# A change to a kernel

A Trainium2 kernel in raw Bass. Each change is traced through the code before it is run; then its result is given, and at the end why.

## The inputs

From the reference program:

~~~python
kernel_name = 'mk_conv_attn_hybrid_d2_conv_nchw512_r4_4c7895'
~~~

The reference program's inputs, by name, type and shape:

~~~text
x: float32 [4, 128, 16, 16]
L0_conv_wq: float32 [16, 128]
L0_conv_bq: float32 [16]
L0_conv_wk: float32 [16, 128]
L0_conv_bk: float32 [16]
L0_conv_wv: float32 [128, 128]
L0_conv_bv: float32 [128]
L0_conv_gamma: float32 [1]
L1_attn_Wk: float32 [128, 128]
L1_attn_Wq: float32 [128, 128]
L1_attn_Wv: float32 [128, 128]
L1_ffn_gate_w: float32 [8, 128]
L1_ffn_w1: float32 [8, 512, 128]
L1_ffn_b1: float32 [8, 512]
L1_ffn_w2: float32 [8, 128, 512]
L1_ffn_b2: float32 [8, 128]
~~~

## The kernel

This version passes the check below. Parts that the changes do not touch are left out, as marked.

~~~python
import numpy as np
import concourse.bass as bass
from concourse import mybir
from concourse.alu_op_type import AluOpType as ALU
from contextlib import ExitStack
B, C, H, W = 4, 128, 16, 16
TOK = H * W
T = B * TOK
HALF = T // 2
NHALF = T // HALF
C8 = C // 8
QK = 32 + C8
HEADS, DK = 8, 16
E, HID = 8, 512
MT = HID // 128
W2N = 2
J = W // W2N
KQ, K4 = 4, 4
TILES = HALF // 128
EPS = 1e-5
GR, HR = 4, 4
BIG = 1e38
RSQRT_MAGIC = float(0x5F3759DF - (1 << 22))
ID0, AVG0, ONE0, MASK0, INDEX0, CONSTS = 0, 128, 256, 320, 323, 331
def hybrid_program(nc, x_in, x_kh_in_dram, convw, convb, bv, gamma, attw, gate, w1, w2, b1, b2, consts, out):
    f32, f32r, i32 = mybir.dt.float32, mybir.dt.float32r, mybir.dt.int32
    ACT = mybir.ActivationFunctionType
    AX = mybir.AxisListType
    scratch = nc.dram_tensor("attn_scratch", (KQ, 128, K4 * J * W), f32, kind="Internal").ap()
    comb_rows_dram = nc.dram_tensor("comb_rows", (NHALF, E, HALF), f32, kind="Internal").ap()
    with ExitStack() as ctx:
        def sb(name, shape, dt=f32):
            return ctx.enter_context(nc.sbuf_tensor(name, shape, dt))
        def sem(name):
            return ctx.enter_context(nc.semaphore(name))
        cst = sb("cst", [128, CONSTS])
        ident, avg = cst[:, ID0:ID0 + 128], cst[:, AVG0:AVG0 + 128]
        ones_par = cst[:, ONE0:ONE0 + 64].rearrange("p (g c) -> p g c", g=2)
        lo_mask, hi_mask, row16 = (cst[:, c:c + 1] for c in (MASK0, MASK0 + 1, MASK0 + 2))
        index = cst[:, INDEX0:INDEX0 + E]
        convw_sb = sb("convw_sb", [128, QK + C])
        convb_sb = sb("convb_sb", [QK, 2])
        bv_sb = sb("bv_sb", [128, C])
        gamma_sb = sb("gamma_sb", [128, 1])
        attw_sb = sb("attw_sb", [128, 5 * 128])
        gate_sb = sb("gate_sb", [128, E])
        b2_sb = sb("b2_sb", [128, E])
        b1_sb = sb("b1_sb", [128, E * MT])
        w1raw = [sb(f"w1raw{s}", [128, HID]) for s in range(2)]
        w1h = [sb(f"w1h{e}", [128, HID], f32r) for e in range(E)]
        w1l = [sb(f"w1l{e}", [128, HID], f32r) for e in range(E)]
        w2_sb = sb("w2_sb", [128, E, HID])
        x_sb = sb("x_sb", [128, T])
        t1 = sb("t1", [128, T])
        t2 = x_sb
        xn = sb("xn", [128, T])
        dev = sb("dev", [128, T])
        sq = sb("sq", [128, T])
        table = sb("table", [1, 1])
        room = sb("room", [128, 8192])
        combB = room[:, 0:4096].rearrange("p (e t) -> p e t", e=E)
        G = room[:, 4096:4096 + GR * HALF].rearrange("p (g t) -> p g t", g=GR)
        part = room[:, 6144:7168].rearrange("p (s t) -> p s t", s=2)
        A = room[:, 0:2048].rearrange("p (k j v) -> p k j v", k=W, j=J)
        S = room[:, 2048:4096].rearrange("p (q j k v) -> p q j k v", q=KQ, j=J, k=K4)
        AT = room[:, 4096:6144].rearrange("p (t n) -> p t n", t=2)
        vT = room[:, 6144:7168].rearrange("p (i c) -> p i c", c=C)
        x_kh = room[:, 7168:8192]
        cq = xn[0:C8, :]
        ck = dev[0:C8, :]
        nv, ny, na = (sb(n, [128, TILES]) for n in ("nv", "ny", "na"))
        cmax = sb("cmax", [128, KQ, J, K4])
        csum = sb("csum", [128, KQ, K4 * J])
        crcp = sb("crcp", [128, KQ, K4 * J])
        kh = [sb(f"kh{g}", [128, T], f32r) for g in range(2)]
        kl = [sb(f"kl{g}", [128, T], f32r) for g in range(2)]
        qh = [sb(f"qh{g}", [128, HALF], f32r) for g in range(2)]
        qs = [sb(f"qs{g}", [128, T], f32r) for g in range(2)]
        q1 = [sb(f"q1{g}", [128, T], f32r) for g in range(2)]
        vpad = sb("vpad", [128, T // 128, HEADS, 32])
# ... lines 81 to 88 left out
        g_gap, g_exp, g_sum, g_rcp = (sb(n, [128, TILES]) for n in ("g_gap", "g_exp", "g_sum", "g_rcp"))
        comb = sb("comb", [128, NHALF, TILES, E])
        combT = sb("combT", [E, T])
        x2h = sb("x2h", [128, T], f32r)
        x2l = sb("x2l", [128, T], f32r)
        PS = ctx.enter_context(nc.psum_tensor("PS", [128, 8, 512], f32))
        x_in_s = [sem(f"x_in{p}") for p in range(NHALF)]
        x_kh_in, bv_in = sem("x_kh_in"), sem("bv_in")
        convw_in, attw_in, cst_in = sem("convw_in"), sem("attw_in"), sem("cst_in")
        w1_in, w2_in = [sem(f"w1_in{s}") for s in range(2)], [sem(f"w2_in{s}") for s in range(2)]
        w1h_ready, w1l_ready = sem("w1h_ready"), sem("w1l_ready")
        proj_done, cq_ready, ck_ready = sem("proj_done"), sem("cq_ready"), sem("ck_ready")
        vT_done, vT_ready, energy_done = sem("vT_done"), sem("vT_ready"), sem("energy_done")
        cmax_ready, shifted, exp_ready = sem("cmax_ready"), sem("shifted"), sem("exp_ready")
        csum_ready, crcp_ready, A_ready = sem("csum_ready"), sem("crcp_ready"), sem("A_ready")
        A_out = [sem(f"A_out{i}") for i in range(KQ)]
        AT_in = [sem(f"AT_in{i}") for i in range(KQ)]
        conv_done, t1_ready = sem("conv_done"), sem("t1_ready")
        table_loaded = sem("table_loaded")
        mean_done, dev_ready, sq_ready = sem("mean_done"), sem("dev_ready"), sem("sq_ready")
        var_done, spread_done, rstd_ready, xn_ready = sem("var_done"), sem("spread_done"), sem("rstd_ready"), sem("xn_ready")
        qkv_done, hi_ready, lo_ready = sem("qkv_done"), sem("hi_ready"), sem("lo_ready")
        v_done, v_ready, vzero = sem("v_done"), sem("v_ready"), sem("vzero")
        raw_done, max_ready, q1_ready = sem("raw_done"), sem("max_ready"), sem("q1_ready")
        nmT_done, nmT_ready = sem("nmT_done"), sem("nmT_ready")
        score_done, prob_ready, paired, pv_done = sem("score_done"), sem("prob_ready"), sem("paired"), sem("pv_done")
# ... lines 115 to 122 left out
        block = ctx.enter_context(nc.Block())
        def cols(p):
            return slice(p * HALF, (p + 1) * HALF)
        RAW_SLOTS = [[(4, 5), (6, 7)], [(5,), (6,), (7,)]]
        SCORE_SLOTS = [[(0, 1), (2, 3)], [(4,), (5,), (6,)]]
        PV_BANK = [6, 7, 7, 7]
        SLOTS = [4 // len(RAW_SLOTS[p][0]) for p in range(NHALF)]
        def slots_before(p, n):
            return 4 * sum(SLOTS[:p]) + n * SLOTS[p]
        VISITS = NHALF * E
        LAG = 3
        STEPS = MT * VISITS
        EARLY = 4
        WEIGH_LAG = 8
        GATING_LAG = [0, 1]
        MEAN_BANK = [0, 4, 4, 4]
        VAR_BANK = [1, 5, 5, 5]
        QK_BANK = [0, 1, 2, 3]
        V_BANK = [4, 6]
        U_BANK, Y_BANK, GATE_BANK = (0, 1), (2, 3), 4
        GATING = [0, 32]
        RAW0, RAW_STEPS, SCORES, UNIT_STEPS, ATTEND_LAST, NORM = 1, 12, 14, 3, 24, 26
        G_LOGITS, G_ORDER, G_EXP, G_WEIGHTS, G_ROWS = 0, 1, 2, 2, 4
        COMB_AFTER = [3, 11]
        LAST_UNIT = 7
        def raw_slots(n):
            n -= RAW0
            if n < 0 or n >= RAW_STEPS:
                return []
            slots = TILES * SLOTS[1]
            return [(TILES + r // SLOTS[1], r % SLOTS[1])
                    for r in range(n * slots // RAW_STEPS, (n + 1) * slots // RAW_STEPS)]
        def scores_unit(n):
            u, rest = divmod(n - SCORES, UNIT_STEPS)
            return 4 + u if rest == 0 and 0 <= u < 4 else None
        def attend_unit(n):
            return LAST_UNIT if n == ATTEND_LAST else scores_unit(n - UNIT_STEPS) if n < ATTEND_LAST else None
        def weigh_visit(n):
            for k in range(VISITS):
                if n == MT * k + WEIGH_LAG + (GATING_LAG[k // E] if k % E == 0 else 0):
                    return k
            return None
        @block.sync
        def _(sp):
            for p in range(NHALF):
                sp.dma_start(x_sb[:, cols(p)], x_in[:, cols(p)]).then_inc(x_in_s[p], 16)
            sp.dma_start(x_kh[:, :], x_kh_in_dram).then_inc(x_kh_in, 16)
            sp.dma_start(attw_sb[:, :], attw).then_inc(attw_in, 16)
            def up_weights(e):
                if e >= 2:
                    sp.wait_ge(w1l_ready, e - 1)
                sp.dma_start(w1raw[e % 2][:, :], w1[:, e * HID:(e + 1) * HID]).then_inc(w1_in[e % 2], 16)
            def down_weights(n):
                half = slice(n * E // 2, (n + 1) * E // 2)
                sp.dma_start(w2_sb[:, half, :], w2[:, half, :]).then_inc(w2_in[n], 16)
            for e in range(2):
                up_weights(e)
            for q in range(KQ):
                sp.wait_ge(A_ready, q + 1)
                sp.dma_start(scratch[q], A[:, q * K4:(q + 1) * K4, :, :].rearrange("p k j v -> p (k j v)"))\
                    .then_inc(A_out[q], 16)
            for q in range(KQ):
                sp.wait_ge(A_out[q], 16)
                src = scratch[q].rearrange("(bw h) (k r) -> (h k) bw r", h=H, k=K4)
                dst = AT[64 * (q % 2):64 * (q % 2) + 64, q // 2, :].rearrange("p (bw r) -> p bw r", bw=2 * B)
                sp.dma_start(dst, src).then_inc(AT_in[q], 16)
            def comb_everywhere(p, part):
                if part == 0:
                    sp.wait_ge(combT_ready, p + 1)
                    sp.dma_start(comb_rows_dram[p], combT[:, cols(p)]).then_inc(comb_out, 16)
                    sp.wait_ge(comb_out, 16 * (p + 1))
                for e in range(E)[part * E // 2:(part + 1) * E // 2]:
                    if p:
                        sp.wait_ge(part_ready, e + 1)
                    sp.dma_start(combB[:, e, :], comb_rows_dram[p, e, :].partition_broadcast(128))\
                        .then_inc(combB_in[e], 16)
            for e in range(2, E):
                up_weights(e)
                if e % 2:
                    continue
                if e < 6:
                    down_weights(e // 2 - 1)
            for p in range(NHALF):
                comb_everywhere(p, 0)
                comb_everywhere(p, 1)
            for p in range(NHALF):
                sp.wait_ge(acc_done, E * (p + 1))
                sp.dma_start(out[:, cols(p)], t2[:, cols(p)]).then_inc(out_sent, 16)
            sp.wait_ge(out_sent, 16 * NHALF)
        @block.gpsimd
        def _(pool):
            nc.gpsimd.memset(vpad[:, :, :, :], 0.0).then_inc(vzero, 1)
            nc.gpsimd.memset(nmx[:, :, :, :], 0.0).then_inc(vzero, 1)
            for q in range(KQ):
                pool.wait_ge(crcp_ready, q + 1)
                a = A[:, q * K4:(q + 1) * K4, :, :].rearrange("p k j v -> p (k j) v")
                nc.gpsimd.tensor_tensor(a, a, crcp[:, q, :].unsqueeze(2).broadcast_to([128, K4 * J, W]), ALU.mult)\
                    .then_inc(A_ready, 1)
            def low_weights(e):
                pool.wait_ge(w1h_ready, e + 1)
                nc.gpsimd.tensor_tensor(w1l[e][:, :], w1raw[e % 2][:, :], w1h[e][:, :].bitcast(f32), ALU.subtract)\
                    .then_inc(w1l_ready, 1)
            def pair(u, s):
                p = u // 4
                w = len(SCORE_SLOTS[p][0])
                pool.wait_ge(prob_ready, slots_before(p, u % 4) + s + 1)
                if u >= 2:
                    pool.wait_ge(pv_done, u - 1)
                a = probs[:, u % 2, w * s:w * s + w, :, :]
                nc.gpsimd.tensor_tensor(pairs[:, u % 2, w * s:w * s + w, :], a[:, :, 0, :], a[:, :, 1, :], ALU.add)\
                    .then_inc(paired, 1)
            def accumulate(k, s, p):
                pool.wait_ge(part_ready, k + 1)
                if not (isinstance(k, int) and k == 0):
                    pool.wait_ge(acc_done, k)
                nc.gpsimd.tensor_tensor(t2[:, cols(p)], t2[:, cols(p)], part[:, s, :], ALU.add).then_inc(acc_done, 1)
            for e in range(E):
                low_weights(e)
            for u in range(4):
                for s in range(SLOTS[0]):
                    pair(u, s)
            for n in range(STEPS):
                if scores_unit(n):
                    for s in range(SLOTS[1]):
                        pair(scores_unit(n), s)
                if n >= WEIGH_LAG and n % MT == 0:
                    k = (n - WEIGH_LAG) // MT
                    accumulate(k, k % 2, k // E)
            for k in range(VISITS - WEIGH_LAG // MT, VISITS):
                accumulate(k, k % 2, 1)
        @block.scalar
        def _(act):
            act.dma_start(convw_sb[:, :], convw).then_inc(convw_in, 16)
            act.dma_start(convb_sb[:, :], convb).then_inc(convw_in, 16)
            act.dma_start(bv_sb[:, :], bv.partition_broadcast(128)).then_inc(bv_in, 16)
            act.dma_start(gamma_sb[:, :], gamma.partition_broadcast(128)).then_inc(bv_in, 16)
            act.dma_start(cst[:, :], consts).then_inc(cst_in, 16)
            act.dma_start(gate_sb[:, :], gate).then_inc(cst_in, 16)
            act.dma_start(b2_sb[:, :], b2).then_inc(cst_in, 16)
            act.dma_start(b1_sb[:, :], b1).then_inc(cst_in, 16)
            act.wait_ge(convw_in, 32)
            for p in range(NHALF):
                act.wait_ge(proj_done, p + 1)
                for b in range(2):
                    nc.scalar.activation(
                        cq[:, (2 * p + b) * TOK:(2 * p + b + 1) * TOK].rearrange("c (j w h) -> c h w j", j=J, w=W2N),
                        PS[0:C8, p, b * TOK:(b + 1) * TOK].rearrange("c (h w j) -> c h w j", h=H, w=W2N),
                        ACT.Identity, bias=convb_sb[0:C8, 0:1]).then_inc(cq_ready, 1)
            for q in range(KQ):
                act.wait_ge(shifted, q + 1)
                nc.scalar.activation(A[:, q * K4:(q + 1) * K4, :, :].rearrange("p k j v -> p j k v"), S[:, q],
                                     ACT.Exp).then_inc(exp_ready, 1)
            act.wait_ge(cst_in, 64)
            def load_table(function):
                nc.scalar.activation(table[0:1, 0:1], cst[0:1, 0:1], function).then_inc(table_loaded, 1)
            def norm_square(n):
                act.wait_ge(dev_ready, n + 1)
                nc.scalar.activation(sq[:, cols(n % 2)], dev[:, cols(n % 2)], ACT.Square).then_inc(sq_ready, 1)
            def high_weights(e):
                act.wait_ge(w1_in[e % 2], 16 * (e // 2 + 1))
                nc.scalar.activation(w1h[e][:, :], w1raw[e % 2][:, :], ACT.Copy).then_inc(w1h_ready, 1)
            def high_part(p, n):
                g = n % 2
                act.wait_ge(qkv_done, 4 * p + n + 1)
                if n < 2:
                    nc.scalar.activation(kh[g][:, cols(p)], PS[:, QK_BANK[n], :], ACT.Copy).then_inc(hi_ready, 1)
                else:
                    if p:
                        act.wait_ge(lo_ready, n + 1)
                    nc.scalar.activation(qh[g][:, :], PS[:, QK_BANK[n], :], ACT.Copy).then_inc(hi_ready, 1)
                    nc.scalar.activation(q1[g][:, cols(p)], PS[:, QK_BANK[n], :], ACT.Identity, scale=hi_mask,
                                         bias=row16).then_inc(q1_ready, 1)
            def exps(u, s):
                p = u // 4
                banks = SCORE_SLOTS[p][(SLOTS[p] * (u % 4) + s) % len(SCORE_SLOTS[p])]
                w = len(banks)
                act.wait_ge(score_done, slots_before(p, u % 4) + s + 1)
                if u >= 2:
                    act.wait_ge(pv_done, u - 1)
                nc.scalar.activation(probs[:, u % 2, w * s:w * s + w, :, :].rearrange("p a b c -> p (a b c)"),
                                     PS[:, banks[0]:banks[0] + w, :].rearrange("p a b -> p (a b)"), ACT.Exp,
                                     scale=DK ** -0.5).then_inc(prob_ready, 1)
            def gate_exp(p):
                act.wait_ge(gap_ready, p + 1)
                nc.scalar.activation(g_exp[:, :], g_gap[:, :], ACT.Exp).then_inc(gexp_ready, 1)
            def gelu(n):
                c = MT * (n // MT % E) + n % MT
                act.wait_ge(up_done, n + 1)
                if n >= GR:
                    act.wait_ge(down_done, n - GR + 1)
                nc.scalar.activation(G[:, n % GR, :], PS[:, U_BANK[n % 2], :], ACT.Gelu, bias=b1_sb[:, c:c + 1])\
                    .then_inc(gelu_done, 1)
# ... lines 315 to 332 left out
            for n in range(STEPS):
# ... lines 334 to 337 left out
                if n == NORM:
                    norm_square(3)
                for p in range(NHALF):
                    g = n - GATING[p]
                    if g == G_EXP:
                        gate_exp(p)
        @block.vector
        def _(dve):
            dve.wait_ge(convw_in, 32)
            for p in range(NHALF):
                dve.wait_ge(proj_done, p + 1)
                nc.vector.tensor_scalar(ck[:, cols(p)], PS[32:QK, p, :], convb_sb[32:QK, 1:2], None, ALU.add)\
                    .then_inc(ck_ready, 1)
            dve.wait_ge(bv_in, 32)
            for i in range(2):
                dve.wait_ge(vT_done, i + 1)
                nc.vector.tensor_tensor(vT[:, 4 * i:4 * i + 4, :],
                                        PS[:, 4 + i, :].rearrange("p (a c) -> p a c", c=C),
                                        bv_sb[:, :].unsqueeze(1).broadcast_to([128, 4, C]), ALU.add).then_inc(vT_ready, 1)
            def shift(q):
                e = PS[:, q, :].rearrange("p (j k v) -> p j k v", j=J, k=K4)
                dve.wait_ge(energy_done, q + 1)
                nc.vector.tensor_reduce(cmax[:, q], e, AX.X, ALU.max).then_inc(cmax_ready, 1)
                dve.wait_ge(cmax_ready, q + 1)
                nc.vector.tensor_tensor(S[:, q], e, cmax[:, q].unsqueeze(3).broadcast_to([128, J, K4, W]),
                                        ALU.subtract).then_inc(shifted, 1)
            def sums(q):
                dve.wait_ge(exp_ready, q + 1)
                nc.vector.tensor_reduce(csum[:, q], A[:, q * K4:(q + 1) * K4, :, :].rearrange("p k j v -> p (k j) v"),
                                        AX.X, ALU.add).then_inc(csum_ready, 1)
                dve.wait_ge(csum_ready, q + 1)
                nc.vector.reciprocal(crcp[:, q], csum[:, q]).then_inc(crcp_ready, 1)
            shift(0)
            for q in range(1, KQ):
                shift(q)
                sums(q - 1)
            sums(KQ - 1)
            dve.wait_ge(cst_in, 64)
            def conv_add(p):
                dve.wait_ge(conv_done, 2 * (p + 1))
                if p == 0:
                    for q in range(NHALF):
                        dve.wait_ge(x_in_s[q], 16)
                nc.vector.scalar_tensor_tensor(
                    t1[:, cols(p)].rearrange("p (b n) -> p b n", b=2), PS[:, 4 + 2 * p:6 + 2 * p, 0:TOK],
                    gamma_sb[:, 0:1], x_sb[:, cols(p)].rearrange("p (b n) -> p b n", b=2),
                    ALU.mult, ALU.add).then_inc(t1_ready, 1)
            steps = [0]
            def then(ins):
                steps[0] += 1
                ins.then_inc(gstep, 1)
                dve.wait_ge(gstep, steps[0])
            def norm_dev(n):
                src = (t1, t2)[n // 2]
                dve.wait_ge(mean_done, n + 1)
                nc.vector.tensor_tensor(dev[:, cols(n % 2)], src[:, cols(n % 2)], PS[:, MEAN_BANK[n], :],
                                        ALU.subtract).then_inc(dev_ready, 1)
# ... lines 395 to 406 left out
            def norm_out(n):
                dve.wait_ge(spread_done, n + 1)
                nc.vector.tensor_tensor(xn[:, cols(n % 2)], dev[:, cols(n % 2)], PS[:, VAR_BANK[n], :],
                                        ALU.mult).then_inc(xn_ready, 1)
            def low_part(p, n):
                g = n % 2
                dve.wait_ge(hi_ready, 4 * p + n + 1)
                if n < 2:
                    nc.vector.tensor_tensor(kl[g][:, cols(p)], PS[:, QK_BANK[n], :], kh[g][:, cols(p)].bitcast(f32),
                                            ALU.subtract).then_inc(lo_ready, 1)
                else:
                    dve.wait_ge(q1_ready, 2 * p + g + 1)
                    nc.vector.scalar_tensor_tensor(qs[g][:, cols(p)], qh[g][:, :].bitcast(f32), lo_mask,
                                                   PS[:, QK_BANK[n], :], ALU.mult, ALU.add).then_inc(lo_ready, 1)
            def values(p):
                dve.wait_ge(v_done, p + 1)
                dst = vpad[:, TILES * p:TILES * (p + 1), :, :].rearrange("p t h c -> p (t h c)")\
                    .rearrange("p (th r) -> p th r", r=64)
                src = PS[:, V_BANK[p], :].rearrange("p (th r) -> p th r", r=32)
                for par in range(2):
                    nc.vector.tensor_copy(dst[:, :, 48 * par:48 * par + DK], src[:, :, DK * par:DK * (par + 1)])\
                        .then_inc(v_ready, 1)
            def raw_max(t, s):
                p = t // TILES
                n = slots_before(p, t % TILES) + s
                banks = RAW_SLOTS[p][(n - slots_before(p, 0)) % len(RAW_SLOTS[p])]
                w = len(banks)
                dve.wait_ge(raw_done, n + 1)
                cols16 = nmx[:, :, t, :].rearrange("p g (j c) -> p j g c", c=32)[:, w * s:w * s + w, :, DK]
                nc.vector.tensor_reduce(cols16, PS[:, banks[0]:banks[0] + w, :].rearrange("p b (g m) -> p b g m", g=2),
                                        AX.X, ALU.max, negate=True).then_inc(max_ready, 1)
            def max_rows(p):
                for g in range(2):
                    dve.wait_ge(nmT_done, 2 * p + g + 1)
                    nc.vector.tensor_tensor(kl[g][:, cols(p)], kl[g][:, cols(p)].bitcast(f32), PS[:, 4 + g, :],
                                            ALU.add).then_inc(nmT_ready, 1)
            def attend(b):
                tok = slice(b * TOK, (b + 1) * TOK)
                dve.wait_ge(pv_done, 2 * (b + 1))
                nc.vector.reciprocal(att[:, b % 2, :], PS[:, PV_BANK[b], TOK:2 * TOK]).then_inc(rcp_ready, 1)
                dve.wait_ge(rcp_ready, b + 1)
                nc.vector.tensor_tensor(att[:, b % 2, :], PS[:, PV_BANK[b], 0:TOK], att[:, b % 2, :], ALU.mult)\
                    .then_inc(att_ready, 1)
                dve.wait_ge(att_ready, b + 1)
                nc.vector.tensor_tensor(t2[:, tok], t1[:, tok], att[:, b % 2, :], ALU.add).then_inc(t2_ready, 1)
            def split_x2(p):
                dve.wait_ge(xn_ready, NHALF + p + 1)
                nc.vector.tensor_copy(x2h[:, cols(p)], xn[:, cols(p)]).then_inc(x2h_ready, 1)
                dve.wait_ge(x2h_ready, p + 1)
                nc.vector.tensor_tensor(x2l[:, cols(p)], xn[:, cols(p)], x2h[:, cols(p)].bitcast(f32), ALU.subtract)\
                    .then_inc(x2l_ready, 1)
            def spread(v):
                return v.unsqueeze(2).broadcast_to([128, TILES, E])
            def top_logits(p):
                dve.wait_ge(logits_done, p + 1)
                for t in range(TILES):
                    last = nc.vector.max(g_top[:, t, :], PS[:, GATE_BANK, t * E:(t + 1) * E])
                then(last)
            def top_experts(p):
                for t in range(TILES):
                    last = nc.vector.max_index(g_at[:, t, :], g_top[:, t, :], PS[:, GATE_BANK, t * E:(t + 1) * E])
                then(last)
                nc.vector.tensor_tensor(g_gap[:, :], g_top[:, :, 1], g_top[:, :, 0], ALU.subtract)\
                    .then_inc(gap_ready, 1)
                for k, onehot in enumerate((g_oh1, g_oh2)):
                    nc.vector.tensor_tensor(onehot[:, :, :], index.unsqueeze(1).broadcast_to([128, TILES, E]),
                                            spread(g_at[:, :, k]), ALU.is_equal).then_inc(onehot_ready, 1)
            def top_weights(p):
                dve.wait_ge(gexp_ready, p + 1)
                dve.wait_ge(onehot_ready, 2 * (p + 1))
                nc.vector.tensor_scalar(g_sum[:, :], g_exp[:, :], 1.0, None, ALU.add).then_inc(gsum_ready, 1)
                then(nc.vector.tensor_tensor(g_oh2[:, :, :], g_oh2[:, :, :], spread(g_exp[:, :]), ALU.mult))
                dve.wait_ge(gsum_ready, p + 1)
                nc.vector.reciprocal(g_rcp[:, :], g_sum[:, :]).then_inc(grcp_ready, 1)
                then(nc.vector.tensor_tensor(g_oh1[:, :, :], g_oh1[:, :, :], g_oh2[:, :, :], ALU.add))
                dve.wait_ge(grcp_ready, p + 1)
                nc.vector.tensor_tensor(comb[:, p], g_oh1[:, :, :], spread(g_rcp[:, :]), ALU.mult)\
                    .then_inc(comb_ready, 1)
            def comb_rows(p):
                dve.wait_ge(combT_done, p + 1)
                nc.vector.tensor_copy(combT[:, cols(p)], PS[0:E, GATE_BANK, :]).then_inc(combT_ready, 1)
            def weigh(k):
                dve.wait_ge(down_done, MT * (k + 1))
                dve.wait_ge(combB_in[k % E], 16 * (k // E + 1))
                if k >= 2:
                    dve.wait_ge(acc_done, k - 1)
                nc.vector.scalar_tensor_tensor(part[:, k % 2, :], PS[:, Y_BANK[k % 2], :], b2_sb[:, k % E:k % E + 1],
                                               combB[:, k % E, :], ALU.add, ALU.mult).then_inc(part_ready, 1)
            conv_add(0)
            norm_dev(0)
# ... lines 497 to 546 left out
                        comb_rows(p)
            for k in range(VISITS - WEIGH_LAG // MT, VISITS):
                weigh(k)
        @block.tensor
        def _(pe):
            mm = nc.tensor.matmul
            pe.wait_ge(convw_in, 32)
            for p in range(NHALF):
                pe.wait_ge(x_in_s[p], 16)
                mm(PS[0:QK, p, :], convw_sb[:, 0:QK], x_sb[:, cols(p)], start=True, stop=True).then_inc(proj_done, 1)
            pe.wait_ge(x_kh_in, 16)
            for b in range(B):
                for kt in range(2):
                    i = 2 * b + kt
                    toks = x_kh[:, i * 128:(i + 1) * 128]
                    last = mm(PS[:, 4 + i // 4, (i % 4) * C:(i % 4 + 1) * C], toks, convw_sb[:, QK:QK + C],
                              start=True, stop=True)
                if b % 2:
                    last.then_inc(vT_done, 1)
            pe.wait_ge(cq_ready, B)
            pe.wait_ge(ck_ready, NHALF)
            for q in range(KQ):
                for j in range(J):
                    for b in range(B):
                        rows = cq[:, b * TOK + j * 32:b * TOK + (j + 1) * 32]
                        last = mm(PS[32 * b:32 * (b + 1), q, j * K4 * W:(j + 1) * K4 * W], rows,
                                  ck[:, b * TOK + q * K4 * W:b * TOK + (q + 1) * K4 * W], start=True, stop=True)
                last.then_inc(energy_done, 1)
            pe.wait_ge(vT_ready, 2)
            def conv_apply(b, kt):
                last = mm(PS[:, 4 + b, 0:TOK], vT[:, 2 * b + kt, :], AT[:, kt, b * TOK:(b + 1) * TOK],
                          start=(kt == 0), stop=(kt == 1))
                if kt:
                    last.then_inc(conv_done, 1)
            def norm_mean(n):
                p = n % 2
                pe.wait_ge((t1_ready, t2_ready)[n // 2], 2 * (p + 1) if n // 2 else p + 1)
                if n == 1:
                    pe.wait_ge(nmT_ready, 2)
                mm(PS[:, MEAN_BANK[n], :], avg, (t1, t2)[n // 2][:, cols(p)], start=True, stop=True)\
                    .then_inc(mean_done, 1)
            def norm_var(n):
                pe.wait_ge(sq_ready, n + 1)
                for t in range(TILES):
                    last = mm(PS[:, VAR_BANK[n], t:t + 1],
                              sq[:, n % 2 * HALF + t * 128:n % 2 * HALF + (t + 1) * 128], avg[:, 0:1],
                              start=True, stop=True)
                last.then_inc(var_done, 1)
            def norm_spread(n):
                pe.wait_ge(rstd_ready, n + 1)
                for t in range(TILES):
                    last = nc.tensor.transpose(PS[:, VAR_BANK[n], t * 128:(t + 1) * 128],
                                               ny[:, t:t + 1].broadcast_to([128, 128]), ident)
                last.then_inc(spread_done, 1)
            def project(p, n):
                if n == 0:
                    pe.wait_ge(xn_ready, p + 1)
                mm(PS[:, QK_BANK[n], :], attw_sb[:, n * 128:(n + 1) * 128], xn[:, cols(p)], start=True, stop=True)\
                    .then_inc(qkv_done, 1)
            def project_v(p):
                for t in range(TILES):
                    last = mm(PS[:, V_BANK[p], t * 128:(t + 1) * 128],
                              xn[:, p * HALF + t * 128:p * HALF + (t + 1) * 128],
                              attw_sb[:, 512:640], start=True, stop=True)
                last.then_inc(v_done, 1)
            def head_rows(j):
                return slice(32 * j, 32 * j + 32)
# ... lines 614 to 632 left out
            def max_transpose(p):
                pe.wait_ge(max_ready, slots_before(p, 4))
                if p:
                    pe.wait_ge(combT_ready, 1)
                for g in range(2):
                    for t in range(TILES):
                        last = nc.tensor.transpose(PS[:, 4 + g, t * 128:(t + 1) * 128], nmx[:, g, TILES * p + t, :],
                                                   ident)
                    last.then_inc(nmT_done, 1)
            def scores(u, s):
# ... lines 643 to 657 left out
                last.then_inc(score_done, 1)
            def attend(u, sums):
                b, g, p = u // 2, u % 2, u // 4
                if not sums:
# ... lines 662 to 675 left out
            def logits(p):
                pe.wait_ge(xn_ready, NHALF + p + 1)
                for t in range(TILES):
                    last = mm(PS[:, GATE_BANK, t * E:(t + 1) * E], xn[:, p * HALF + t * 128:p * HALF + (t + 1) * 128],
                              gate_sb[:, :], start=True, stop=True)
                last.then_inc(logits_done, 1)
            def comb_rows(p):
                pe.wait_ge(comb_ready, p + 1)
                for t in range(TILES):
                    last = nc.tensor.transpose(PS[0:E, GATE_BANK, t * 128:(t + 1) * 128], comb[:, p, t, :], ident)
                last.then_inc(combT_done, 1)
            def up(n):
# ... lines 688 to 699 left out
                if n % (MT * E) == 0:
                    pe.wait_ge(x2l_ready, p + 1)
                mm(o, w1h[e][:, ms], x2l[:, cols(p)], start=False, stop=True).then_inc(up_done, 1)
            def down(n):
                k, m = n // MT, n % MT
                e = k % E
                if m == 0:
                    if k in (0, E // 2):
                        pe.wait_ge(w2_in[k // (E // 2)], 16)
                    if k >= 2:
                        pe.wait_ge(part_ready, k - 1)
                pe.wait_ge(gelu_done, n + 1)
                mm(PS[:, Y_BANK[k % 2], :], w2_sb[:, e, m * 128:(m + 1) * 128], G[:, n % GR, :],
                   start=(m == 0), stop=(m == MT - 1)).then_inc(down_done, 1)
            pe.wait_ge(cst_in, 64)
            for kt in range(2):
                pe.wait_ge(AT_in[2 * kt], 16)
                pe.wait_ge(AT_in[2 * kt + 1], 16)
                for b in range(2):
                    conv_apply(b, kt)
            for kt in range(2):
                conv_apply(2, kt)
            norm_mean(0)
            for kt in range(2):
                conv_apply(3, kt)
            norm_var(0)
            norm_spread(0)
            pe.wait_ge(attw_in, 16)
            for n in range(4):
                project(0, n)
            project_v(0)
# ... lines 731 to 786 left out
def kernel(**inputs):
# ... lines 788 to 790 left out
    def by_parity(w):
        w = w.reshape(C, HEADS // 2, 2, 1, DK).transpose(0, 2, 1, 3, 4)
        return np.broadcast_to(w, (C, 2, HEADS // 2, 2, DK)).reshape(C, 256)
    consts = np.zeros((128, CONSTS), np.float32)
# ... lines 795 to 797 left out
    consts[:, ONE0 + 32 + DK:ONE0 + 64] = 1.0
    consts[:, MASK0] = np.where(np.arange(128) % 32 < DK, 0.0, -1.0)
    consts[:, MASK0 + 1] = np.arange(128) % 32 < DK
    consts[:, MASK0 + 2] = np.arange(128) % 32 == DK
    consts[:, INDEX0:INDEX0 + E] = np.arange(E)
    arrays = {
        "x": a["x"].reshape(B, C, TOK).transpose(1, 0, 2).reshape(C, T),
        "x_kh": a["x"].reshape(B, C, H, KQ, K4).transpose(1, 0, 3, 2, 4).reshape(C, T),
        "convw": np.concatenate([a["L0_conv_wq"].T, np.zeros((C, 32 - C8), np.float32), a["L0_conv_wk"].T,
                                 a["L0_conv_wv"].T], axis=1),
        "convb": np.stack([np.pad(a["L0_conv_bq"], (0, 32)), np.pad(a["L0_conv_bk"], (32, 0))], axis=1),
        "bv": a["L0_conv_bv"],
        "gamma": a["L0_conv_gamma"],
        "attw": np.concatenate([by_parity(a["L1_attn_Wk"]), by_parity(a["L1_attn_Wq"]), a["L1_attn_Wv"]], axis=1),
        "gate": a["L1_ffn_gate_w"].T,
        "w1": a["L1_ffn_w1"].transpose(2, 0, 1).reshape(C, E * HID),
        "w2": a["L1_ffn_w2"].reshape(E, C, MT, 128).transpose(3, 0, 2, 1).reshape(128, E, HID),
        "b1": a["L1_ffn_b1"].reshape(E, MT, 128).transpose(2, 0, 1).reshape(128, E * MT),
        "b2": a["L1_ffn_b2"].T,
# ... lines 817 to 820 left out
    args = [nc.dram_tensor(k, v.shape, mybir.dt.from_np(v.dtype), kind="ExternalInput").ap()
            for k, v in arrays.items()]
    out = nc.dram_tensor("out", (C, T), mybir.dt.float32, kind="ExternalOutput").ap()
# ... lines 824 to 827 left out
~~~

## The check

Each version is built for the chip and then run in the instruction-level simulator with its race detector on. The run must end, and the outputs must be finite and agree with the reference within bounds. A version can fail by a data race, a semaphore race, a deadlock, NaN or inf, wrong values, a read of memory that it has not written, or a refusal by the build. The simulator fills memory that was never written with NaN and refuses most reads of bytes that still belong to an earlier tile.

## Change 1, to the kernel above

~~~diff
--- before.py
+++ after.py
@@ -9,24 +9,23 @@
 HALF = T // 2
 NHALF = T // HALF
 C8 = C // 8
-QK = 32 + C8
+QK = 2 * C8
 HEADS, DK = 8, 16
 E, HID = 8, 512
 MT = HID // 128
-W2N = 2
-J = W // W2N
-KQ, K4 = 4, 4
+K2N = 2
+K8 = W // K2N
+WQ, W4 = 4, 4
 TILES = HALF // 128
 EPS = 1e-5
 GR, HR = 4, 4
 BIG = 1e38
 RSQRT_MAGIC = float(0x5F3759DF - (1 << 22))
 ID0, AVG0, ONE0, MASK0, INDEX0, CONSTS = 0, 128, 256, 320, 323, 331
-def hybrid_program(nc, x_in, x_kh_in_dram, convw, convb, bv, gamma, attw, gate, w1, w2, b1, b2, consts, out):
+def hybrid_program(nc, x_in, convw, convb, bv, gamma, attw, gate, w1, w2, b1, b2, consts, out):
     f32, f32r, i32 = mybir.dt.float32, mybir.dt.float32r, mybir.dt.int32
     ACT = mybir.ActivationFunctionType
     AX = mybir.AxisListType
-    scratch = nc.dram_tensor("attn_scratch", (KQ, 128, K4 * J * W), f32, kind="Internal").ap()
     comb_rows_dram = nc.dram_tensor("comb_rows", (NHALF, E, HALF), f32, kind="Internal").ap()
     with ExitStack() as ctx:
         def sb(name, shape, dt=f32):
@@ -39,7 +38,7 @@
         lo_mask, hi_mask, row16 = (cst[:, c:c + 1] for c in (MASK0, MASK0 + 1, MASK0 + 2))
         index = cst[:, INDEX0:INDEX0 + E]
         convw_sb = sb("convw_sb", [128, QK + C])
-        convb_sb = sb("convb_sb", [QK, 2])
+        convb_sb = sb("convb_sb", [96 + C8, 1])
         bv_sb = sb("bv_sb", [128, C])
         gamma_sb = sb("gamma_sb", [128, 1])
         attw_sb = sb("attw_sb", [128, 5 * 128])
@@ -61,17 +60,15 @@
         combB = room[:, 0:4096].rearrange("p (e t) -> p e t", e=E)
         G = room[:, 4096:4096 + GR * HALF].rearrange("p (g t) -> p g t", g=GR)
         part = room[:, 6144:7168].rearrange("p (s t) -> p s t", s=2)
-        A = room[:, 0:2048].rearrange("p (k j v) -> p k j v", k=W, j=J)
-        S = room[:, 2048:4096].rearrange("p (q j k v) -> p q j k v", q=KQ, j=J, k=K4)
-        AT = room[:, 4096:6144].rearrange("p (t n) -> p t n", t=2)
-        vT = room[:, 6144:7168].rearrange("p (i c) -> p i c", c=C)
-        x_kh = room[:, 7168:8192]
-        cq = xn[0:C8, :]
-        ck = dev[0:C8, :]
+        A = room[:, 0:2048].rearrange("p (k w v) -> p w k v", k=K8, w=W)
+        S = room[:, 2048:4096].rearrange("p (q w k v) -> p q w k v", q=WQ, w=W4, k=K8)
+        vT = room[:, 4096:5120].rearrange("p (k c) -> p k c", c=C)
+        cq = room[0:32 + C8, 5120:7168].rearrange("p (b w h k) -> p b w h k", b=B, w=W, h=H)
+        ck = room[0:32 + C8, 7168:7680].rearrange("p (b n) -> p b n", b=B)
         nv, ny, na = (sb(n, [128, TILES]) for n in ("nv", "ny", "na"))
-        cmax = sb("cmax", [128, KQ, J, K4])
-        csum = sb("csum", [128, KQ, K4 * J])
-        crcp = sb("crcp", [128, KQ, K4 * J])
+        cmax = sb("cmax", [128, WQ, W4 * K8])
+        csum = sb("csum", [128, WQ, W4, K8])
+        crcp = sb("crcp", [128, WQ, W4, K8])
         kh = [sb(f"kh{g}", [128, T], f32r) for g in range(2)]
         kl = [sb(f"kl{g}", [128, T], f32r) for g in range(2)]
         qh = [sb(f"qh{g}", [128, HALF], f32r) for g in range(2)]
@@ -93,7 +90,7 @@
         x2l = sb("x2l", [128, T], f32r)
         PS = ctx.enter_context(nc.psum_tensor("PS", [128, 8, 512], f32))
         x_in_s = [sem(f"x_in{p}") for p in range(NHALF)]
-        x_kh_in, bv_in = sem("x_kh_in"), sem("bv_in")
+        convb_in, bv_in, czero, tzero = sem("convb_in"), sem("bv_in"), sem("czero"), sem("tzero")
         convw_in, attw_in, cst_in = sem("convw_in"), sem("attw_in"), sem("cst_in")
         w1_in, w2_in = [sem(f"w1_in{s}") for s in range(2)], [sem(f"w2_in{s}") for s in range(2)]
         w1h_ready, w1l_ready = sem("w1h_ready"), sem("w1l_ready")
@@ -101,8 +98,6 @@
         vT_done, vT_ready, energy_done = sem("vT_done"), sem("vT_ready"), sem("energy_done")
         cmax_ready, shifted, exp_ready = sem("cmax_ready"), sem("shifted"), sem("exp_ready")
         csum_ready, crcp_ready, A_ready = sem("csum_ready"), sem("crcp_ready"), sem("A_ready")
-        A_out = [sem(f"A_out{i}") for i in range(KQ)]
-        AT_in = [sem(f"AT_in{i}") for i in range(KQ)]
         conv_done, t1_ready = sem("conv_done"), sem("t1_ready")
         table_loaded = sem("table_loaded")
         mean_done, dev_ready, sq_ready = sem("mean_done"), sem("dev_ready"), sem("sq_ready")
@@ -166,7 +161,7 @@
         def _(sp):
             for p in range(NHALF):
                 sp.dma_start(x_sb[:, cols(p)], x_in[:, cols(p)]).then_inc(x_in_s[p], 16)
-            sp.dma_start(x_kh[:, :], x_kh_in_dram).then_inc(x_kh_in, 16)
+            sp.dma_start(cst[:, :], consts).then_inc(cst_in, 16)
             sp.dma_start(attw_sb[:, :], attw).then_inc(attw_in, 16)
             def up_weights(e):
                 if e >= 2:
@@ -177,15 +172,9 @@
                 sp.dma_start(w2_sb[:, half, :], w2[:, half, :]).then_inc(w2_in[n], 16)
             for e in range(2):
                 up_weights(e)
-            for q in range(KQ):
-                sp.wait_ge(A_ready, q + 1)
-                sp.dma_start(scratch[q], A[:, q * K4:(q + 1) * K4, :, :].rearrange("p k j v -> p (k j v)"))\
-                    .then_inc(A_out[q], 16)
-            for q in range(KQ):
-                sp.wait_ge(A_out[q], 16)
-                src = scratch[q].rearrange("(bw h) (k r) -> (h k) bw r", h=H, k=K4)
-                dst = AT[64 * (q % 2):64 * (q % 2) + 64, q // 2, :].rearrange("p (bw r) -> p bw r", bw=2 * B)
-                sp.dma_start(dst, src).then_inc(AT_in[q], 16)
+            sp.dma_start(gate_sb[:, :], gate).then_inc(cst_in, 16)
+            sp.dma_start(b2_sb[:, :], b2).then_inc(cst_in, 16)
+            sp.dma_start(b1_sb[:, :], b1).then_inc(cst_in, 16)
             def comb_everywhere(p, part):
                 if part == 0:
                     sp.wait_ge(combT_ready, p + 1)
@@ -211,12 +200,13 @@
             sp.wait_ge(out_sent, 16 * NHALF)
         @block.gpsimd
         def _(pool):
+            nc.gpsimd.memset(room[0:32 + C8, 5120:7680], 0.0).then_inc(czero, 1)
             nc.gpsimd.memset(vpad[:, :, :, :], 0.0).then_inc(vzero, 1)
             nc.gpsimd.memset(nmx[:, :, :, :], 0.0).then_inc(vzero, 1)
-            for q in range(KQ):
+            for q in range(WQ):
                 pool.wait_ge(crcp_ready, q + 1)
-                a = A[:, q * K4:(q + 1) * K4, :, :].rearrange("p k j v -> p (k j) v")
-                nc.gpsimd.tensor_tensor(a, a, crcp[:, q, :].unsqueeze(2).broadcast_to([128, K4 * J, W]), ALU.mult)\
+                a = A[:, q * W4:(q + 1) * W4, :, :]
+                nc.gpsimd.tensor_tensor(a, a, crcp[:, q].unsqueeze(3).broadcast_to([128, W4, K8, W]), ALU.mult)\
                     .then_inc(A_ready, 1)
             def low_weights(e):
                 pool.wait_ge(w1h_ready, e + 1)
@@ -253,25 +243,24 @@
         @block.scalar
         def _(act):
             act.dma_start(convw_sb[:, :], convw).then_inc(convw_in, 16)
-            act.dma_start(convb_sb[:, :], convb).then_inc(convw_in, 16)
+            act.dma_start(convb_sb[:, :], convb).then_inc(convb_in, 16)
             act.dma_start(bv_sb[:, :], bv.partition_broadcast(128)).then_inc(bv_in, 16)
             act.dma_start(gamma_sb[:, :], gamma.partition_broadcast(128)).then_inc(bv_in, 16)
-            act.dma_start(cst[:, :], consts).then_inc(cst_in, 16)
-            act.dma_start(gate_sb[:, :], gate).then_inc(cst_in, 16)
-            act.dma_start(b2_sb[:, :], b2).then_inc(cst_in, 16)
-            act.dma_start(b1_sb[:, :], b1).then_inc(cst_in, 16)
-            act.wait_ge(convw_in, 32)
+            act.wait_ge(tzero, 1)
+            nc.scalar.activation(table[0:1, 0:1], table[0:1, 0:1], ACT.Exp).then_inc(table_loaded, 1)
+            act.wait_ge(convb_in, 16)
+            act.wait_ge(czero, 1)
             for p in range(NHALF):
                 act.wait_ge(proj_done, p + 1)
-                for b in range(2):
-                    nc.scalar.activation(
-                        cq[:, (2 * p + b) * TOK:(2 * p + b + 1) * TOK].rearrange("c (j w h) -> c h w j", j=J, w=W2N),
-                        PS[0:C8, p, b * TOK:(b + 1) * TOK].rearrange("c (h w j) -> c h w j", h=H, w=W2N),
-                        ACT.Identity, bias=convb_sb[0:C8, 0:1]).then_inc(cq_ready, 1)
-            for q in range(KQ):
+                pair = slice(2 * p, 2 * p + 2)
+                nc.scalar.activation(cq[0:C8, pair, :, :, 0].rearrange("c b w h -> c b h w"),
+                                     PS[64:64 + C8, p, :].rearrange("c (b h w) -> c b h w", b=2, h=H),
+                                     ACT.Identity, bias=convb_sb[64:64 + C8, 0:1]).then_inc(cq_ready, 1)
+                nc.scalar.activation(ck[32:32 + C8, pair, :], PS[32:32 + C8, p, 0:TOK].rearrange("c (b n) -> c b n", b=2),
+                                     ACT.Identity, bias=convb_sb[32:32 + C8, 0:1]).then_inc(ck_ready, 1)
+            for q in range(WQ):
                 act.wait_ge(shifted, q + 1)
-                nc.scalar.activation(A[:, q * K4:(q + 1) * K4, :, :].rearrange("p k j v -> p j k v"), S[:, q],
-                                     ACT.Exp).then_inc(exp_ready, 1)
+                nc.scalar.activation(A[:, q * W4:(q + 1) * W4, :, :], S[:, q], ACT.Exp).then_inc(exp_ready, 1)
             act.wait_ge(cst_in, 64)
             def load_table(function):
                 nc.scalar.activation(table[0:1, 0:1], cst[0:1, 0:1], function).then_inc(table_loaded, 1)
@@ -343,35 +332,47 @@
                         gate_exp(p)
         @block.vector
         def _(dve):
-            dve.wait_ge(convw_in, 32)
+            nc.vector.memset(table[0:1, 0:1], 0.0).then_inc(tzero, 1)
+            dve.wait_ge(convb_in, 16)
+            dve.wait_ge(czero, 1)
             for p in range(NHALF):
                 dve.wait_ge(proj_done, p + 1)
-                nc.vector.tensor_scalar(ck[:, cols(p)], PS[32:QK, p, :], convb_sb[32:QK, 1:2], None, ALU.add)\
-                    .then_inc(ck_ready, 1)
-            dve.wait_ge(bv_in, 32)
-            for i in range(2):
+                pair = slice(2 * p, 2 * p + 2)
+                nc.vector.tensor_scalar(cq[32:32 + C8, pair, :, :, 1].rearrange("c b w h -> c b h w"),
+                                        PS[96:96 + C8, p, :].rearrange("c (b h w) -> c b h w", b=2, h=H),
+                                        convb_sb[96:96 + C8, 0:1], None, ALU.add).then_inc(cq_ready, 1)
+                nc.vector.tensor_scalar(ck[0:C8, pair, :], PS[0:C8, p, 0:TOK].rearrange("c (b n) -> c b n", b=2),
+                                        convb_sb[0:C8, 0:1], None, ALU.add).then_inc(ck_ready, 1)
+            def values(i):
                 dve.wait_ge(vT_done, i + 1)
                 nc.vector.tensor_tensor(vT[:, 4 * i:4 * i + 4, :],
                                         PS[:, 4 + i, :].rearrange("p (a c) -> p a c", c=C),
                                         bv_sb[:, :].unsqueeze(1).broadcast_to([128, 4, C]), ALU.add).then_inc(vT_ready, 1)
             def shift(q):
-                e = PS[:, q, :].rearrange("p (j k v) -> p j k v", j=J, k=K4)
+                e = PS[:, q, :].rearrange("p (g v) -> p g v", v=W)
                 dve.wait_ge(energy_done, q + 1)
                 nc.vector.tensor_reduce(cmax[:, q], e, AX.X, ALU.max).then_inc(cmax_ready, 1)
                 dve.wait_ge(cmax_ready, q + 1)
-                nc.vector.tensor_tensor(S[:, q], e, cmax[:, q].unsqueeze(3).broadcast_to([128, J, K4, W]),
+                nc.vector.tensor_tensor(S[:, q].rearrange("p w k v -> p (w k) v"), e,
+                                        cmax[:, q].unsqueeze(2).broadcast_to([128, W4 * K8, W]),
                                         ALU.subtract).then_inc(shifted, 1)
             def sums(q):
                 dve.wait_ge(exp_ready, q + 1)
-                nc.vector.tensor_reduce(csum[:, q], A[:, q * K4:(q + 1) * K4, :, :].rearrange("p k j v -> p (k j) v"),
-                                        AX.X, ALU.add).then_inc(csum_ready, 1)
+                nc.vector.tensor_reduce(csum[:, q], A[:, q * W4:(q + 1) * W4, :, :], AX.X, ALU.add)\
+                    .then_inc(csum_ready, 1)
                 dve.wait_ge(csum_ready, q + 1)
                 nc.vector.reciprocal(crcp[:, q], csum[:, q]).then_inc(crcp_ready, 1)
             shift(0)
-            for q in range(1, KQ):
-                shift(q)
-                sums(q - 1)
-            sums(KQ - 1)
+            shift(1)
+            sums(0)
+            shift(2)
+            sums(1)
+            dve.wait_ge(bv_in, 32)
+            values(0)
+            shift(3)
+            sums(2)
+            values(1)
+            sums(3)
             dve.wait_ge(cst_in, 64)
             def conv_add(p):
                 dve.wait_ge(conv_done, 2 * (p + 1))
@@ -550,34 +551,43 @@
         @block.tensor
         def _(pe):
             mm = nc.tensor.matmul
-            pe.wait_ge(convw_in, 32)
+            pe.wait_ge(convw_in, 16)
             for p in range(NHALF):
                 pe.wait_ge(x_in_s[p], 16)
-                mm(PS[0:QK, p, :], convw_sb[:, 0:QK], x_sb[:, cols(p)], start=True, stop=True).then_inc(proj_done, 1)
-            pe.wait_ge(x_kh_in, 16)
-            for b in range(B):
-                for kt in range(2):
-                    i = 2 * b + kt
-                    toks = x_kh[:, i * 128:(i + 1) * 128]
-                    last = mm(PS[:, 4 + i // 4, (i % 4) * C:(i % 4 + 1) * C], toks, convw_sb[:, QK:QK + C],
+                x2 = x_sb[:, cols(p)].rearrange("c (b g n) -> c g b n", b=2, g=K2N)
+                for g in range(K2N):
+                    mm(PS[64 + 32 * g:64 + 32 * g + C8, p, :], convw_sb[:, 0:C8], x_sb[:, cols(p)], start=True, stop=True)
+                for g in range(K2N):
+                    last = mm(PS[32 * g:32 * g + C8, p, 0:TOK].rearrange("c (b n) -> c b n", b=2), convw_sb[:, C8:QK],
+                              x2[:, g], start=True, stop=True)
+                last.then_inc(proj_done, 1)
+            def energy(q):
+                if q == 0:
+                    pe.wait_ge(cq_ready, 2 * NHALF)
+                    pe.wait_ge(ck_ready, 2 * NHALF)
+                for w in range(W4):
+                    for b in range(B):
+                        last = mm(PS[32 * b:32 * (b + 1), q, w * K8 * W:(w + 1) * K8 * W],
+                                  cq[:, b, W4 * q + w, :, :].rearrange("c h k -> c (h k)"), ck[:, b, :],
+                                  start=True, stop=True)
+                last.then_inc(energy_done, 1)
+            x_k = x_sb[:, :].rearrange("c (n k) -> c k n", k=K8)
+            def conv_values(i):
+                for k in range(4 * i, 4 * i + 4):
+                    last = mm(PS[:, 4 + i, (k % 4) * C:(k % 4 + 1) * C], x_k[:, k, :], convw_sb[:, QK:QK + C],
                               start=True, stop=True)
-                if b % 2:
-                    last.then_inc(vT_done, 1)
-            pe.wait_ge(cq_ready, B)
-            pe.wait_ge(ck_ready, NHALF)
-            for q in range(KQ):
-                for j in range(J):
+                last.then_inc(vT_done, 1)
+            def conv_apply(g):
+                if g == 0:
+                    pe.wait_ge(vT_ready, 2)
+                pe.wait_ge(A_ready, 2 * (g + 1))
+                for k in range(K8):
                     for b in range(B):
-                        rows = cq[:, b * TOK + j * 32:b * TOK + (j + 1) * 32]
-                        last = mm(PS[32 * b:32 * (b + 1), q, j * K4 * W:(j + 1) * K4 * W], rows,
-                                  ck[:, b * TOK + q * K4 * W:b * TOK + (q + 1) * K4 * W], start=True, stop=True)
-                last.then_inc(energy_done, 1)
-            pe.wait_ge(vT_ready, 2)
-            def conv_apply(b, kt):
-                last = mm(PS[:, 4 + b, 0:TOK], vT[:, 2 * b + kt, :], AT[:, kt, b * TOK:(b + 1) * TOK],
-                          start=(kt == 0), stop=(kt == 1))
-                if kt:
-                    last.then_inc(conv_done, 1)
+                        rows = slice(32 * b, 32 * (b + 1))
+                        last = mm(PS[:, 4 + b, g * 128:(g + 1) * 128], vT[rows, k, :],
+                                  A[rows, 8 * g:8 * (g + 1), k, :], start=(k == 0), stop=(k == K8 - 1))
+                        if g and k == K8 - 1:
+                            last.then_inc(conv_done, 1)
             def norm_mean(n):
                 p = n % 2
                 pe.wait_ge((t1_ready, t2_ready)[n // 2], 2 * (p + 1) if n // 2 else p + 1)
@@ -711,17 +721,16 @@
                 pe.wait_ge(gelu_done, n + 1)
                 mm(PS[:, Y_BANK[k % 2], :], w2_sb[:, e, m * 128:(m + 1) * 128], G[:, n % GR, :],
                    start=(m == 0), stop=(m == MT - 1)).then_inc(down_done, 1)
+            for q in range(2):
+                energy(q)
+            for i in range(2):
+                conv_values(i)
+            for q in range(2, WQ):
+                energy(q)
+            for g in range(2):
+                conv_apply(g)
             pe.wait_ge(cst_in, 64)
-            for kt in range(2):
-                pe.wait_ge(AT_in[2 * kt], 16)
-                pe.wait_ge(AT_in[2 * kt + 1], 16)
-                for b in range(2):
-                    conv_apply(b, kt)
-            for kt in range(2):
-                conv_apply(2, kt)
             norm_mean(0)
-            for kt in range(2):
-                conv_apply(3, kt)
             norm_var(0)
             norm_spread(0)
             pe.wait_ge(attw_in, 16)
@@ -802,10 +811,9 @@
     consts[:, INDEX0:INDEX0 + E] = np.arange(E)
     arrays = {
         "x": a["x"].reshape(B, C, TOK).transpose(1, 0, 2).reshape(C, T),
-        "x_kh": a["x"].reshape(B, C, H, KQ, K4).transpose(1, 0, 3, 2, 4).reshape(C, T),
-        "convw": np.concatenate([a["L0_conv_wq"].T, np.zeros((C, 32 - C8), np.float32), a["L0_conv_wk"].T,
-                                 a["L0_conv_wv"].T], axis=1),
-        "convb": np.stack([np.pad(a["L0_conv_bq"], (0, 32)), np.pad(a["L0_conv_bk"], (32, 0))], axis=1),
+        "convw": np.concatenate([a["L0_conv_wq"].T, a["L0_conv_wk"].T, a["L0_conv_wv"].T], axis=1),
+        "convb": np.concatenate([np.pad(v, (0, 32 - C8)) for v in (a["L0_conv_bk"], a["L0_conv_bk"], a["L0_conv_bq"])]
+                                + [a["L0_conv_bq"]])[:, None],
         "bv": a["L0_conv_bv"],
         "gamma": a["L0_conv_gamma"],
         "attw": np.concatenate([by_parity(a["L1_attn_Wk"]), by_parity(a["L1_attn_Wq"]), a["L1_attn_Wv"]], axis=1),
~~~

### Trace

1. The hunks, in order.
- Constants: `QK` 48→32. `K2N=2, K8=8, WQ=W4=4` replace `W2N, J, KQ, K4`. The `x_kh` argument and `scratch` go.
- `convb_sb` becomes [112,1].
- `room` views: A 0–2047 as (k w v), S 2048–4095, vT 4096–5119, cq 5120–7167 and ck 7168–7679 on partitions 0–47. `cmax`, `csum` and `crcp` get new shapes.
- Semaphores: `convb_in, czero, tzero` come; `x_kh_in, A_out, AT_in` go.
- sync: loads cst, gate, b2, b1; the DRAM round trip goes.
- gpsimd: a memset of cq/ck, and a new view for the multiply.
- scalar: early Exp on `table`, one cq and one ck write per p.
- vector: table memset, the other cq and ck writes, `values(i)` interleaved with the softmax.
- tensor: four projections per p into bank p, `energy`, `conv_values`, `conv_apply(g)`.
- Host: `convw` and `convb` repacked, `x_kh` removed.

2. Host against SBUF. `convw` has 16+16+128 = 160 columns and `convw_sb` is QK+C = 160. Columns 0:16 are q, `C8:QK` = 16:32 are k, 32:160 are v. `convb` has 3·32+16 = 112 rows: k at 0 and 32, q at 64 and 96. The readers use `convb_sb[0:C8]` and `[32:32+C8]` for ck, `[64:64+C8]` and `[96:96+C8]` for cq. They agree. The small tiles keep 128 floats each.

3. Projections. For p=0, q goes to PS[64:80,0,:] and PS[96:112,0,:], full 512 columns. k goes to PS[0:16,0,0:256] and PS[32:48,0,0:256]. `x2[:, g]` is [128,2,128]: for each b, image rows 8g..8g+7. The output is viewed [16,2,128] as well. Does one `start=True` clear another group's bits? By the Trainium skill on PSUM the zero region is bank × written quadrants. These are four different quadrants and single matmuls, so no. The one `proj_done` is on the last matmul, and matmuls complete in program order.

4. Reads of bank p. ACT reads quadrants 2 and 1, DVE reads 3 and 0. Can both hit one bank × quadrant? ACT only touches 64:80 and 32:48, DVE only 96:112 and 0:16. They never share one, while PE is in bank 1 or waiting. Output starts are 0 and 32; reading from 64 or 96 and writing elsewhere is a lane shift, like the earlier `ck[0:16]` from PS[32:48], and both sides start on quadrants.

5. Access shapes. `cq[0:C8, pair, :, :, 0]` turned to b h w has steps 512, 2, 32: three free dims. PSUM is contiguous b h w. The element (b,h,w) lands at b·512+w·32+h·2+k. Correct.

6. Never-written bytes in cq/ck? `energy` contracts 48 partitions. Partitions 16–31, cq k=1 on 0–15 and cq k=0 on 32–47 come only from the memset of `room[0:48, 5120:7680]`. It covers both views exactly. ACT and DVE each wait `czero` 1 before writing, and PE waits for them, so the zeros are ordered. 0·finite adds nothing. Closed by `dve.wait_ge(czero, 1)` and its ACT twin.

7. Counts. cq_ready: ACT 2 + DVE 2 = 4 = `2 * NHALF`. ck_ready likewise 4. Two engines raise one semaphore; can a wait be met by the wrong mix? The wait is for the full total, so only all four meet it.

8. Energy. For b, w the stationary operand has 32 columns (h k2), output partitions 32b+2h+k2. Columns are w·128 + k8·16 + v. k2=0 picks partitions 0–15 (rows 0–7), k2=1 picks 32–47 (rows 8–15). So the value is q[b,h,w]·k[b,8·k2+k8,v]. The previous layout gave the same product for row K and column v. Four column tiles share bank q in different quadrants; all have the same row start, so no row-tile clash. Writing banks 0 and 1 over the projections follows both ready waits.

9. Softmax. `e` has groups g=(w k), 32 of 16. `cmax[:, q]` is [128,32] and S merged is (w k) v. Exp writes A[:, 4q:4q+4] with steps w 16, k 256, v 1. Sum, reciprocal and multiply use [4,8,16], [4,8]. Is the gpsimd multiply too deep? It has three free dims, and the Trainium skill on DVE operands names three 3-D patterns for tensor_tensor, with the partition carried apart. It fits. GpSimd touches no PSUM.

10. A's slices are now interleaved. ACT writes q+1 while gpsimd multiplies q. Offsets are k·256+w·16+v with w in disjoint quarters: q=0 w 0–3, q=1 w 4–7. No byte is shared. The multiply of q follows `crcp_ready` q+1, after the sum read it.

11. Values. `x_k[:, k, :]` takes token n·8+k, n = 32b+2h+k2, that is column K=8·k2+k. Partition n matches energy's partition, and k matches k8. Banks 4 and 5 get four blocks of 128. DVE waits `vT_done` 1 then 2 and `bv_in` 32. The name `values` is defined again later in the same function, but `values(0)` and `values(1)` run before that def; they get the first one.

12. Apply. k=0..7, b=0..3: `vT[rows, k, :]` × `A[rows, 8g:8g+8, k, :]` into bank 4+b, columns g·128. For fixed k, (w v) is contiguous, 128 elements; the operand is viewed [32,8,16] against a 2-D output of 128 columns. Does the builder refuse differing ranks? Element counts match; no printed line shows such a check, so this stays a small doubt. The sum runs over b's 32 partitions and eight k: all (h,K). Result column w·16+v, as conv_add expects.

13. Row tiles in one bank? Row tile b writes only bank 4+b, so concurrent row tiles never share a bank. Does g=1's `start` destroy g=0? Group g=0 has k=7 issued before g=1 k=0, nothing accumulates on it later, and only bits are cleared. Within a bank only one group is open. `vT_ready` 2 guards the overwrite of banks 4 and 5.

14. Waits. `A_ready` 2 then 4: g=0 reads w 0–7 = q 0,1; g=1 reads q 2,3. conv_done rises at g=1, k=7 for b=0..3: 4 in all. conv_add(0) waits 2 (banks 4, 5), conv_add(1) waits 4.

15. Deadlock? PE runs energy 0,1, conv_values 0,1, energy 2,3 with waits only at energy(0). DVE: shift 0,1, sums 0, shift 2, sums 1, values 0, shift 3, sums 2, values 1, sums 3. Each of these DVE waits needs PE work that has no later DVE dependence, ACT exp of an earlier shift, DVE's own earlier reduce, or the `bv_in` loads. Gpsimd needs only crcp. No cycle. `tzero` is raised first on DVE, before ACT's wait.

16. DMA semaphores. convw_in has one DMA, PE waits 16. convb_in 16. cst_in still sums to 64 and printed waits use 64. No wait on AT_in, A_out or x_kh_in remains in printed lines. `table_loaded` rises once more; no printed line waits on it, and part of the scalar stream is left out.

17. Reuse of `room`. gelu writes G over vT/cq after `up_done`, and PE issues up after all conv matmuls; weigh writes part over cq after `down_done`. combB overwrites A and S after combT_ready, which follows combT_done from PE. norm_mean(0) writes bank 0 after t1_ready, raised after DVE's shifts. All ordered.

18. Weighing. No fault found. The riskiest new access is the 48-partition contraction of cq and ck with its unwritten lanes, closed by the memset of `room[0:32 + C8, 5120:7680]` and the `czero` waits. Remaining doubt is builder rules on the 3-D moving operand and the 48-row by 32-column tile. A pass is expected.

Verdict before the run: it passes the check (chance of passing: 84 in 100).

### Result

The version passed the check. It also gave the right result on a Trainium2 chip.

## Why change 1 passed

A near version failed with a data race:

~~~text
PsumBankConflict: PSUM bank conflict (core 0): Activation READ(PS) and the earlier DVE READ(PS) both use PSUM bank 0, partitions 64-95, and nothing orders them: the earlier instruction is DVE instruction #2 and engine Activation is only synchronized with DVE instructions through #1.
[cut]
~~~

From that version to this one:

~~~diff
--- before.py
+++ after.py
@@ -39,5 +39,5 @@
         index = cst[:, INDEX0:INDEX0 + E]
         convw_sb = sb("convw_sb", [128, QK + C])
-        convb_sb = sb("convb_sb", [64 + C8, 1])
+        convb_sb = sb("convb_sb", [96 + C8, 1])
         bv_sb = sb("bv_sb", [128, C])
         gamma_sb = sb("gamma_sb", [128, 1])
@@ -340,6 +340,6 @@
                 pair = slice(2 * p, 2 * p + 2)
                 nc.vector.tensor_scalar(cq[32:32 + C8, pair, :, :, 1].rearrange("c b w h -> c b h w"),
-                                        PS[64:64 + C8, p, :].rearrange("c (b h w) -> c b h w", b=2, h=H),
-                                        convb_sb[64:64 + C8, 0:1], None, ALU.add).then_inc(cq_ready, 1)
+                                        PS[96:96 + C8, p, :].rearrange("c (b h w) -> c b h w", b=2, h=H),
+                                        convb_sb[96:96 + C8, 0:1], None, ALU.add).then_inc(cq_ready, 1)
                 nc.vector.tensor_scalar(ck[0:C8, pair, :], PS[0:C8, p, 0:TOK].rearrange("c (b n) -> c b n", b=2),
                                         convb_sb[0:C8, 0:1], None, ALU.add).then_inc(ck_ready, 1)
@@ -556,5 +556,6 @@
                 pe.wait_ge(x_in_s[p], 16)
                 x2 = x_sb[:, cols(p)].rearrange("c (b g n) -> c g b n", b=2, g=K2N)
-                mm(PS[64:64 + C8, p, :], convw_sb[:, 0:C8], x_sb[:, cols(p)], start=True, stop=True)
+                for g in range(K2N):
+                    mm(PS[64 + 32 * g:64 + 32 * g + C8, p, :], convw_sb[:, 0:C8], x_sb[:, cols(p)], start=True, stop=True)
                 for g in range(K2N):
                     last = mm(PS[32 * g:32 * g + C8, p, 0:TOK].rearrange("c (b n) -> c b n", b=2), convw_sb[:, C8:QK],
@@ -812,5 +813,6 @@
         "x": a["x"].reshape(B, C, TOK).transpose(1, 0, 2).reshape(C, T),
         "convw": np.concatenate([a["L0_conv_wq"].T, a["L0_conv_wk"].T, a["L0_conv_wv"].T], axis=1),
-        "convb": np.concatenate([np.pad(a["L0_conv_bk"], (0, 32 - C8))] * 2 + [a["L0_conv_bq"]])[:, None],
+        "convb": np.concatenate([np.pad(v, (0, 32 - C8)) for v in (a["L0_conv_bk"], a["L0_conv_bk"], a["L0_conv_bq"])]
+                                + [a["L0_conv_bq"]])[:, None],
         "bv": a["L0_conv_bv"],
         "gamma": a["L0_conv_gamma"],
~~~

The place most likely to break is the projected query. Both readers need the same 16 rows, one copy for each half of `cq`, and nothing orders the scalar queue against the vector queue between `proj_done` and `energy`. The loop `mm(PS[64 + 32 * g:64 + 32 * g + C8, p, :], ...)` computes the query twice, into partitions 64–79 and 96–111 of bank p. ScalarE then reads `PS[64:64 + C8, p, :]` and VectorE reads `PS[96:96 + C8, p, :]`. The key copies are split the same way: VectorE at 0–15, ScalarE at 32–47. The two engines therefore never share a bank and quadrant.

The near version had one query copy at 64, and both engines read it. Its message names exactly that: an Activation read and DVE instruction #2, bank 0, partitions 64–95. Bank 0 means p = 0. DVE #1 is likely the `table` memset, which ScalarE awaits through `tzero`, and #2 likely the `tensor_scalar` into `cq[32:32 + C8, ...]`.

The rule is in the message, and the Trainium skill's PSUM page states it too: any two of TensorE, ScalarE and VectorE that access one bank × 32-partition quadrant at the same time collide, a read against a read included, while different quadrants run clean. By that page the near version could also do harm on a chip, if the two reads overlap in time (not run).

The trace in hindsight. Step 4 decided it: it asked whether ACT and DVE can meet in one bank × quadrant, and closed it with the partitions 64:80 and 32:48 against 96:112 and 0:16. The near version's message confirms that this was the live risk.



Step 18 ranked the memset and `czero` as the riskiest access, though the near failure lay in step 4's place.

The result settles the doubts of step 12 (the [32,8,16] moving operand against a 128-column output) and step 18 (the 48-row by 32-column tile): the build takes them and the values are right. Step 9 carried a VectorE page's operand form over to a GpSimd multiply, a guess that the build bears out. Step 16 rested partly on left-out scalar lines.

To carry over. When a change splits the evacuation of one matmul result between ScalarE and VectorE with nothing ordering them, list each engine's PSUM bank and 32-partition quadrant, and count two reads of the same quadrant as a conflict.
